# A change to a kernel

A Trainium2 kernel in Tile. Each change is traced through the code before it is run; then its result is given, and at the end why.

## The inputs

From the reference program:

~~~python
kernel_name = 'mk_conv_preact_d2_conv_nchw96_fb47f2'
~~~

The reference program's inputs, by name, type and shape:

~~~text
x: float32 [8, 96, 128, 128]
L0_conv_W_is: float32 [384, 96, 1, 3]
L0_conv_b_is: float32 [384]
L0_conv_W_ss: float32 [384, 96, 3]
L0_conv_b_ss: float32 [384]
L1_conv_dec_filters: float32 [384, 1, 6, 6]
L1_conv_rec_w: float32 [96, 4, 6, 6]
L1_conv_ln_w: float32 [96]
L1_conv_ln_b: float32 [96]
L1_conv_se_w1: float32 [18, 288]
L1_conv_se_b1: float32 [18]
L1_conv_se_w2: float32 [288, 18]
L1_conv_se_b2: float32 [288]
L1_conv_in_proj_w: float32 [384, 96]
L1_conv_conv_w: float32 [192, 1, 3, 3]
L1_conv_conv_b: float32 [192]
L1_conv_x_proj_w: float32 [4, 38, 192]
L1_conv_dt_w: float32 [4, 192, 6]
L1_conv_dt_b: float32 [4, 192]
L1_conv_A_logs: float32 [768, 16]
L1_conv_Ds: float32 [768]
L1_conv_out_norm_w: float32 [192]
L1_conv_out_norm_b: float32 [192]
L1_conv_out_proj_w: float32 [96, 192]
~~~

## The kernel

This version passes the check below. Parts that the changes do not touch are left out, as marked.

~~~python
from contextlib import ExitStack
import concourse.bass as bass
import concourse.tile as tile
from concourse import mybir
from concourse._compat import with_exitstack
F32 = mybir.dt.float32
AF = mybir.ActivationFunctionType
ALU = mybir.AluOpType
AX = mybir.AxisListType
PSUM = bass.MemoryType.PSUM
DRAM = bass.MemoryType.DRAM
B, C, H, W = 8, 96, 128, 128
H2, W2 = H // 2, W // 2
L = H2 * W2
DI = 192
NS = 16
NG = 3
RB = 4
# ... lines 19 to 21 left out
CH = 512
NCHK = L // CH
GN = 2
NSHORT = 12
# ... lines 26 to 48 left out
def forward_kernel(ctx: ExitStack, tc: tile.TileContext, i, out):
# ... lines 50 to 70 left out
    with ExitStack() as s:
        wp = s.enter_context(tc.tile_pool(name="l0w", bufs=1))
        blk = s.enter_context(tc.tile_pool(name="l0blk", bufs=2))
# ... lines 74 to 82 left out
        def place(lanes, chunk, src):
            for m in range(3):
                nc.sync.dma_start(wq[lanes, chunk, m, 0:96], src[:, m, :])
                nc.sync.dma_start(wq[lanes, chunk, m, 96:128], src[:, 3, 32 * m:32 * m + 32])
# ... lines 87 to 105 left out
        for k in range(NBLK):
            xb = blk.tile([128, B, RB * W], F32, name="xb")
# ... lines 108 to 112 left out
        with tc.tile_pool(name="gn0ps", bufs=2, space=PSUM) as ps:
# ... lines 114 to 126 left out
        ps = s.enter_context(tc.tile_pool(name="l0ps", bufs=2, space=PSUM))
        for k in range(NBLK):
            rows = slice(k * RB, (k + 1) * RB)
            xb = blk.tile([128, B, RB * W], F32, name="xb")
# ... lines 131 to 173 left out
            for r in range(RB):
                at = [((r + 2) % 4, k + (r + 2) // 4)]
# ... lines 176 to 184 left out
        with tc.tile_pool(name="gn1ps", bufs=2, space=PSUM) as pn:
# ... lines 186 to 194 left out
    with ExitStack() as s:
        wp = s.enter_context(tc.tile_pool(name="bw", bufs=1))
# ... lines 197 to 207 left out
        with tc.tile_pool(name="setup", bufs=1) as su, tc.tile_pool(name="setps", bufs=1, space=PSUM) as sps:
            cm = su.tile([C, 2, 2], F32, name="cm")
            nc.vector.tensor_reduce(cm, cen, AX.X, ALU.add)
            nc.vector.tensor_scalar_mul(cm, cm, -1.0 / C)
            nc.vector.tensor_tensor(cen, cen, cm.unsqueeze(3).to_broadcast([C, 2, 2, C]), ALU.add)
# ... lines 213 to 225 left out
            for px in range(2):
                for q in range(4):
                    for hf in range(2):
                        nc.sync.dma_start(
                            wl[64 * px + 16 * q:64 * px + 16 * q + 16, hf].rearrange("p g y x f -> p (g y x f)"),
                            i["dec"][64 * px + 32 * (q % 2) + 16 * hf:64 * px + 32 * (q % 2) + 16 * hf + 16, :])
            nc.vector.memset(w8, 0.0)
            for px in range(2):
                for p2 in range(2):
                    ln = slice(64 * px + 32 * p2, 64 * px + 32 * p2 + 32)
# ... lines 236 to 242 left out
            nc.sync.dma_start(zrow, ww[:, 0, 0:W2])
# ... lines 244 to 252 left out
            for oy in range(2):
                ln = slice(64 * oy, 64 * oy + 64)
                for p2 in range(2):
                    for ty in range(2):
                        y = 2 * ty + oy - p2
                        if 0 <= y <= 2:
                            for hf in range(2):
                                for px in range(2):
                                    nc.vector.tensor_copy(w8[ln, :, hf, ty, :, 4 * px + 2 * p2:4 * px + 2 * p2 + 2],
                                                          wl[ln, hf, :, y, :, 2 * px:2 * px + 2])
# ... lines 263 to 284 left out
        sg = s.enter_context(tc.tile_pool(name="bsg", bufs=NSHORT))
        io = s.enter_context(tc.tile_pool(name="bio", bufs=2))
        bcp = s.enter_context(tc.tile_pool(name="bbc", bufs=6))
        sp = s.enter_context(tc.tile_pool(name="bs", bufs=2))
        psh = s.enter_context(tc.tile_pool(name="bpsh", bufs=2, space=PSUM))
        psy = s.enter_context(tc.tile_pool(name="bpsy", bufs=1, space=PSUM))
        ps = s.enter_context(tc.tile_pool(name="bps", bufs=3, space=PSUM))
        def short(name):
            return sg.tile([128, 512], F32, name=name, tag="short")
        xw = wp.tile([128, 2, 2, 128], F32, name="xw")
        nc.vector.memset(xw, 0.0)
        for odr in range(2):
            bc0, dt0 = (0, 64) if odr == 0 else (64, 0)
            for kk in range(2):
                k = odr + 2 * kk
                for part_i, (d0, m) in enumerate(((0, 128), (128, 64))):
                    for t in range(2):
                        for j in range(GN):
                            nc.sync.dma_start(
                                xw[0:m, odr, part_i, bc0 + 32 * kk + GN * t + j:bc0 + 32 * kk + 32:2 * GN],
                                i["xprojT"][d0:d0 + m, k, 6 + NS * t + j:6 + NS * t + NS:GN])
                    nc.sync.dma_start(xw[0:m, odr, part_i, dt0 + 32 * kk:dt0 + 32 * kk + 6],
                                      i["xprojT"][d0:d0 + m, k, 0:6])
# ... lines 308 to 330 left out
        on = wp.tile([128, 128], F32, name="on")
        nc.vector.memset(on, 1.0 / DI)
        ceny = wp.tile([128, 2, DI], F32, name="ceny")
        nc.vector.memset(ceny, 0.0)
        for part_i, (d0, m) in enumerate(parts):
            nc.sync.dma_start(ceny[0:m, part_i, d0:d0 + m], i["ident"][0:m, 0:m])
        nc.vector.tensor_scalar_add(ceny, ceny, -1.0 / DI)
        nc.sync.dma_start(ceny[64:128, 1, :], ceny[0:64, 1, :])
        cend = wp.tile([128, 2, DI], F32, name="cend")
# ... lines 340 to 346 stand in the diff
            nc.vector.tensor_reduce(dsum[0:m, part_i:part_i + 1], dsk[0:m, part_i, :], AX.X, ALU.add)
# ... lines 348 to 356 stand in the diff
        b1 = wp.tile([18, 1], F32, name="b1")
        nc.sync.dma_start(b1, i["se_b1"])
        w2 = wp.tile([18, GW, 128], F32, name="w2")
        nc.vector.memset(w2, 0.0)
        b2n = wp.tile([128, GW], F32, name="b2n")
        nc.vector.memset(b2n, 1e4)
        for oy in range(2):
            for f in range(3):
                for hf in range(2):
# ... lines 366 to 369 left out
        nc.vector.tensor_scalar_mul(w1, w1, 1.0 / L)
        nc.vector.tensor_scalar_mul(b2n, b2n, -1.0)
        xps = [wp.tile([C + 1, 18, W2 + 2], F32, name=f"xp{t}") for t in range(2)]
        for t in xps:
            nc.vector.memset(t, 0.0)
            nc.vector.memset(t[C:C + 1, :, 1:W2 + 1], 1.0)
        turn_u = wp.tile([128, W2, TURN], F32, name="turn_u")
# ... lines 377 to 380 left out
        tc.no_sync_barrier()
        pinned = {}
        seen = [len(tc.nc.cur_bb.bb.instructions)]
        def pin():
            traced = tc.nc.cur_bb.bb.instructions
            for ins in traced[seen[0]:]:
                prev = pinned.get(ins.engine)
                if prev is not None:
                    tc.add_manual_dep(ins, prev.name, mybir.DependencyInfo(
# ... lines 390 to 395 stand in the diff
                self.due, self.rank, self.gen, self.after = due, due - urgent, gen, list(after)
                self.take, self.give = take, give
# ... lines 398 to 409 stand in the diff
            return all(free[r] >= names.count(r) for r in names)
        def write(left, engines):
            moved = True
            able = [job for job in jobs if job.started or
                    job.due <= now[0] and job.slot <= at_slot[0] and all(a.done and a.at < now[0] for a in job.after)]
            while moved:
                moved = False
                for job in able:
                    if job.done:
                        continue
                    if not job.started:
                        if not takes(job.take):
                            continue
                        for r in job.take:
                            free[r] -= 1
                        job.started = True
                        job.advance(now[0] - 99)
                        job.at = now[0] - 99
                    while not job.done:
                        eng, us, wait, take, give = job.next
                        if eng not in engines or now[0] < job.at + (wait if wait < 3 else 2 * wait) or not takes(take):
# ... lines 431 to 434 left out
                        for r in take:
                            free[r] -= 1
                        held = give
                        job.advance(now[0])
                        for r in held:
                            free[r] += 1
                        moved = True
                    if job.done:
                        jobs.remove(job)
        def add(due, gen, after=(), take=(), give=(), urgent=0, slot=-1):
            job = Job(due, gen, after, take, give, urgent, slot)
            jobs.append(job)
            jobs.sort(key=lambda j: j.rank)
            return job
        EARLY, LATE = ("SP", "PE", "ACT"), ("DVE", "POOL")
        BANK, SHORT, NONE = ("bank",), ("short",), ()
        def hasten(job):
            if not job.done and job.rank > -1e9:
                job.due, job.rank = min(job.due, now[0]), -1e9
# ... lines 454 to 459 stand in the diff
            while not all(j.done for j in until):
                big = dict(SP=1e9, PE=1e9, ACT=1e9, DVE=1e9, POOL=1e9)
                write(dict(big), EARLY)
                write(dict(big), LATE)
                now[0] += 1
                pin()
        def analysis(b, begin, end):
            part = io.tile([96, GW, H2 // 16], F32, name="part")
            llss, us, made, was = {}, {}, {}, {}
            NJ = H2 // 16
            def due(j, o=0.0):
                return begin + (end - begin) * (j + o) / (NJ + 1)
            def bands(j, g):
                yield "SP", 0, 0, NONE, NONE
                if g % 3 == 0:
                    llss[j, g // 3] = short("lls")
                lls = llss[j, g // 3]
                wa = io.tile([128, 6, 128], F32, name="wa")
                nc.sync.dma_start(wa.rearrange("p t c -> p (t c)"), wa_d[:, 6 * 128 * g:6 * 128 * g + 6 * 128])
                raw = io.tile([128, 9, W], F32, name="raw")
                for px in range(2):
                    nc.sync.dma_start(raw[64 * px:64 * px + 64],
                                      x1_d[b, g, :, :, 8 * j:8 * j + 9, :].rearrange("q c t w -> (q c) t w"))
                for px in range(2):
                    yield "ACT", 1.15, (3 if px == 0 else 0), (("ph",) if px == 0 else NONE), (("raw",) if px else NONE)
                    if px == 0:
                        ph = io.tile([128, 9, W2 + 2], F32, name="ph")
                    p = slice(64 * px, 64 * px + 64)
                    nc.scalar.activation(ph[p, :, 1:W2 + 1], raw[p, :, px::2], AF.Identity,
                                         scale=scr[p, g, b:b + 1], bias=bir[p, g, b:b + 1])
                    a, z = (2, W2) if px == 0 else (1, W2 - 1)
                    nc.scalar.copy(ph[p, :, 0:W2 + 2:W2 + 1], ph[p, :, a:z + 1:z - a])
                for ty in range(2):
                    for tx in range(3):
                        yield "PE", 0.87, (1 if ty == tx == 0 else 0), (BANK if ty == tx == 0 else NONE), NONE
                        if ty == tx == 0:
                            pd = ps.tile([128, 8, W2], F32, name="pd", tag="mm")
                        nc.tensor.matmul(pd, wa[:, 3 * ty + tx, :], ph[:, ty:ty + 8, tx:tx + W2],
                                         start=(ty == tx == 0), stop=(ty == 1 and tx == 2))
                yield "ACT", 0.75, 2, NONE, NONE
                pdf = pd.rearrange("p r w -> p (r w)")
                his = short("his")
                nc.scalar.activation(his[0:96], pdf[0:96], AF.Copy, accum_out=part[:, g, j:j + 1])
                yield "ACT", 0.9, 0, NONE, BANK + ("ph", "wa")
                nc.scalar.copy(lls[32 * (g % 3):32 * (g % 3) + 32], pdf[96:128])
                nc.scalar.dma_start(hi_d[b][g, :, 512 * j:512 * j + 512], his[0:96])
            def norm(j, oy):
                yield "PE", 1.72, 1, BANK, NONE
                pm = ps.tile([C, 512], F32, name="pm", tag="mm")
# ... lines 509 to 511 left out
                sq = short("sq")
                nc.scalar.activation(sq[0:C], pm, AF.Square)
                yield "DVE", 0.68, 2, NONE, BANK
                xc = short("xc")
                nc.vector.tensor_copy(xc[0:C], pm)
                yield "PE", 0.86, 1, BANK, NONE
                pv = ps.tile([C, 512], F32, name="pv", tag="mm")
# ... lines 519 to 522 left out
                yield "DVE", 0.8, 2, NONE, BANK
                xp, other = xps[j % 2], xps[(j + 1) % 2]
                x3, v3 = (t.rearrange("p (r w) -> p r w", w=W2) for t in (xc[0:C], pv))
                nc.vector.tensor_mul(xp[0:C, 1 + oy:17 + oy:2, 1:W2 + 1], x3, v3)
                r, k, inside = (0, 0, j > 0) if oy == 0 else (17, 7, j < NJ - 1)
                nc.gpsimd.memset(xp[C:C + 1, r, 1:W2 + 1], 1.0 if inside else 0.0)
                if inside:
                    nc.vector.tensor_mul(other[0:C, 17 - r, 1:W2 + 1], x3[:, k], v3[:, k])
                else:
                    nc.gpsimd.memset(xp[0:C, r, :], 0.0)
            def silu(pre, name):
                yield "ACT", 0.62, 2, NONE, NONE
                e = short("e")
# ... lines 536 to 539 left out
                yield "DVE", 0.68, 2, NONE, BANK
                made[name] = short(name)
                nc.vector.tensor_mul(made[name], pre, e)
            def project(j, part_i):
                d0, m = parts[part_i]
                xp, r = xps[j // 2 % 2], j % 2 * 8
                pc = None
                for tap in range(9):
                    yield "PE", 0.87, (1 if tap == 0 else 0), (BANK if tap == 0 else NONE), NONE
                    if tap == 0:
                        pc = ps.tile([128, 8, W2], F32, name="pc", tag="mm")
                    ty, tx = divmod(tap, 3)
                    nc.tensor.matmul(pc, wc[:, tap, d0:d0 + 128], xp[:, r + ty:r + ty + 8, tx:tx + W2],
                                     start=(tap == 0), stop=(tap == 8))
                yield from silu(pc.rearrange("p r w -> p (r w)"), f"u{j}{part_i}")
                u = made[f"u{j}{part_i}"]
                yield "ACT", 1.45, 2, NONE, NONE
                hl = 8 * j % TURN
                turn = (turn_u if part_i == 0 else turn_r)[0:m, :, hl:hl + 8]
                nc.scalar.copy(turn.rearrange("p w h -> p h w"), u[0:m].rearrange("p (h w) -> p h w", w=W2))
                nc.scalar.dma_start(u_d[b][0, d0:d0 + m, 512 * j:512 * j + 512], u[0:m])
                if part_i == 1:
                    yield "SP", 0, 0, NONE, NONE
                    nc.sync.dma_start(sz_d[b][128:192, 512 * j:512 * j + 512], u[64:128])
            def gate(j):
                yield "PE", 0.86, 1, BANK, NONE
                pz = ps.tile([128, 8, W2], F32, name="pz", tag="mm")
                r = j % 2 * 8
                nc.tensor.matmul(pz, winT, xps[j // 2 % 2][:, r + 1:r + 9, 1:W2 + 1], start=True, stop=True)
# ... lines 569 to 571 left out
            def x_proj(odr, rhs, at):
                bp, dp = (slice(0, 64), slice(64, 128)) if odr == 0 else (slice(64, 128), slice(0, 64))
                yield "PE", 1.72, 1, BANK, NONE
                px = ps.tile([128, 512], F32, name="px", tag="mm")
                for part_i, (d0, m) in enumerate(parts):
                    nc.tensor.matmul(px, xw[0:m, odr, part_i, :], rhs[part_i], start=(part_i == 0), stop=(part_i == 1))
                yield "ACT", 0.68, 2, NONE, BANK
                bcs = short("bcs")
                nc.scalar.activation(bcs, px, AF.Identity, bias=onecol[:, odr:odr + 1])
                yield "ACT", 1.0, 0, NONE, NONE
                for dst, src in ((bc_d[b][odr], bcs[bp.start:bp.start + 32]),
                                 (bc_d[b][odr + 2], bcs[bp.start + 32:bp.start + 64]),
                                 (dt_d[b][dp], bcs[dp])):
                    nc.scalar.dma_start(at(dst), src if odr == 0 else src.rearrange("p (w h) -> p w h", h=TURN))
# ... lines 586 to 601 left out
            def attention():
                yield "DVE", 0.15, 2, NONE, NONE
                pooled = io.tile([96, GW], F32, name="pooled")
                nc.vector.tensor_reduce(pooled, part, AX.X, ALU.add)
                yield "PE", 0.9, 1, BANK, NONE
                p1 = ps.tile([18, 1], F32, name="p1", tag="mm")
                for g in range(GW):
                    nc.tensor.matmul(p1, w1[:, g, :], pooled[:, g:g + 1], start=(g == 0), stop=(g == GW - 1))
                yield "ACT", 0.25, 2, NONE, BANK
                hs = io.tile([18, 1], F32, name="hs")
                nc.scalar.activation(hs, p1, AF.Relu, bias=b1)
                for g in range(GW):
                    yield "PE", 0.2, 1, BANK, NONE
                    p2 = ps.tile([128, 1], F32, name="p2", tag="mm")
                    nc.tensor.matmul(p2, w2[:, g, :], hs, start=True, stop=True)
                    yield "ACT", 0.7, 2, NONE, BANK
                    at = attn[:, g, b:b + 1]
                    nc.scalar.activation(at, p2, AF.Exp, scale=-1.0, bias=b2n[:, g:g + 1])
                    nc.scalar.activation(at, at, AF.Ln, bias=1.0)
                    nc.scalar.activation(at, at, AF.Exp, scale=-1.0)
            def put(at, gen, **more):
                return add(at, gen, urgent=60, **more)
            ends, last_bands = [], []
            normed, rows, old = {}, {}, []
            def conv(j):
                nonlocal old
                at = lambda o: due(j // 2 + 1, 0.5 * (j % 2) + 0.5 * o + 0.25)
                first = list(old)
                seen = [*normed[j // 2], *(normed[j // 2 + 1] if j % 2 and j // 2 + 1 < NJ else [])]
                pr = [put(at(0.3 * q), project(j, q), after=[*seen, *first], take=SHORT * 2, give=SHORT)
                      for q in range(2)]
                gt = put(at(0.2), gate(j), after=normed[j // 2], take=SHORT * 2, give=SHORT * 2)
                rd = put(at(0.6), rows_done(j), after=pr, take=SHORT, give=SHORT * 3)
                rows[j] = [*pr, gt]
                ends.extend([*pr, gt, rd])
                if j % 2:
                    group = [*rows[j - 1], *rows[j]]
                    td = put(at(0.62), turned(j // 2), after=group)
                    cl = [put(at(0.65 + 0.1 * c), columns(j // 2, c), after=group, take=SHORT, give=SHORT)
# ... lines 641 to 643 left out
            for j in range(NJ):
                bd = []
                for g in range(GW):
                    bd.append(put(due(j, 0.16 * g), bands(j, g), after=[bd[g - g % 3]] if g % 3 else [],
                                  take=SHORT * (1 if g % 3 else 2) + ("raw", "wa"), give=SHORT))
                last_bands.extend(bd)
                before = [t for k in (2 * j - 4, 2 * j - 3) for t in rows.get(k, ())]
                n0 = put(due(j + 1), norm(j, 0), after=[*bd, *before, *(normed[j - 1] if j else [])],
                         take=SHORT * 2, give=SHORT * 2)
                n1 = put(due(j + 1, 0.05), norm(j, 1), after=[*bd, *before, n0, *rows.get(2 * j - 2, ())], take=SHORT * 2, give=SHORT * 4)
                normed[j] = [n0, n1]
                if j > 0:
                    conv(2 * j - 1)
# ... lines 657 to 667 stand in the diff
                    nc.scalar.activation(wgs[g][:, t:t + 3], wgs[g][:, t:t + 3], AF.Copy, scale=attn[:, g, b:b + 1])
# ... lines 669 to 675 stand in the diff
                    nc.sync.dma_start(ph[:, 0, :], zrow)
                if j == H2 // 16 - 1:
                    nc.sync.dma_start(ph[:, 8, :], zrow)
                for oy in range(2):
                    m0, m1 = max(8 * j - 1 + oy, 0), min(8 * j + 8 + oy, H2 // 2)
                    t = m0 - (8 * j - 1 + oy)
                    p = 64 * oy
# ... lines 683 to 705 stand in the diff
                for q in range(4):
# ... lines 707 to 719 stand in the diff
                y, t, u, z = (short(n) for n in ("yo", "to", "uo", "zo"))
                for tile_o, src in ((y, y_d[b][0]), (t, y_d[b][1]), (u, u_d[b][0]), (z, sz_d[b])):
                    nc.sync.dma_start(tile_o, src[0:128, o])
                yt, uz = short("yt"), short("uz")
                for tile_o, lower, upper in ((yt, y_d[b][0], y_d[b][1]), (uz, u_d[b][0], sz_d[b])):
                    nc.sync.dma_start(tile_o[0:64], lower[128:192, o])
                    nc.sync.dma_start(tile_o[64:128], upper[128:192, o])
                terms = ((0, 128, ceny, y), (0, 128, ceny, t), (0, 128, cend, u), (1, 128, ceny, yt), (1, 64, cend, uz))
                sq, g, zs = (t, yt), (u, y), (z, uz[64:128])
                pf = [None, None]
                for part_i, (d0, m) in enumerate(parts):
                    for n, (k_i, k, weights, rhs) in enumerate(terms):
                        yield "PE", 0.86, (3 if part_i == n == 0 else 0), (BANK if n == 0 else NONE), NONE
                        if n == 0:
                            pf[part_i] = ps.tile([m, 512], F32, name="pf", tag="mm")
                        nc.tensor.matmul(pf[part_i], weights[0:k, k_i, d0:d0 + m], rhs[0:k],
                                         start=(n == 0), stop=(n == len(terms) - 1))
                for part_i, (d0, m) in enumerate(parts):
                    yield "ACT", 0.6, (2 if part_i == 0 else 0), NONE, NONE
                    nc.scalar.activation(sq[part_i][0:m], pf[part_i], AF.Square)
                for part_i, (d0, m) in enumerate(parts):
                    yield "DVE", 0.68, (2 if part_i == 0 else 0), NONE, BANK
                    nc.vector.tensor_mul(g[part_i][0:m], pf[part_i], zs[part_i][0:m])
                yield "PE", 1.72, 1, BANK, NONE
                pv = ps.tile([C, 512], F32, name="pv", tag="mm")
                for part_i, (d0, m) in enumerate(parts):
                    nc.tensor.matmul(pv, on[0:m, 0:C], sq[part_i][0:m], start=(part_i == 0), stop=(part_i == 1))
                yield "ACT", 1.3, 2, NONE, BANK
# ... lines 748 to 750 left out
                yield "PE", 1.72, 0, BANK, NONE
                po = ps.tile([C, 512], F32, name="po", tag="mm")
                for part_i, (d0, m) in enumerate(parts):
                    nc.tensor.matmul(po, wow[0:m, part_i, 0, :], g[part_i][0:m],
                                     start=(part_i == 0), stop=(part_i == 1))
                yield "DVE", 0.68, 2, NONE, BANK
                nc.vector.tensor_mul(lo[0:C], po, rs[0:C])
                yield "PE", 1.72, 1, BANK, NONE
                pq = ps.tile([C, 512], F32, name="pq", tag="mm")
                for part_i, (d0, m) in enumerate(parts):
                    nc.tensor.matmul(pq, wow[128 - m:128, part_i, 1, :], zs[part_i],
                                     start=(part_i == 0), stop=(part_i == 1))
                yield "DVE", 0.68, 2, NONE, BANK
                nc.vector.tensor_add(lo[0:C], pq, lo[0:C])
                yield "SP", 0, 2, NONE, NONE
# ... lines 766 to 772 stand in the diff
        chunks = [(b, p, c) for b in range(B) for p, c in order]
        PASS = NS // GN // 2
        SLOTS = 6 * PASS
        IMAGE = (2 * SLOTS - 6) * len(order)
        total = SLOTS * len(chunks)
        NBLOCKS = 2 * PASS * len(chunks)
        def place(s):
            ci, slot = divmod(s, SLOTS)
            r, q, k = slot // (3 * PASS), slot // PASS % 3, slot % PASS
            return ci, r, q, 2 * PASS * ci + PASS * r + k, GN * (PASS * r + k)
        def edges(ci):
            return (0, CH - 1) if chunks[ci][1] == 0 else (CH - 1, 0)
# ... lines 785 to 789 left out
        def load_dt(ci):
            b, p, c = chunks[ci]
            yield "SP", 0, 0, NONE, NONE
            dts[ci] = sp.tile([128, CH], F32, name="dt", bufs=1)
            nc.sync.dma_start(dts[ci], dt_d[b][:, c * CH:(c + 1) * CH])
        def softplus(ci, q):
            b, p, c = chunks[ci]
            cs = slice(c * CH, (c + 1) * CH)
            yield "SP", 0, 0, NONE, NONE
            du = sp.tile([128, CH], F32, name="du", bufs=5)
# ... lines 800 to 802 left out
            yield "PE", 0.86, 4, BANK, (("dt",) if q == 2 else NONE)
            pt = ps.tile([128, CH], F32, name="pt", tag="mm")
            nc.tensor.matmul(pt, dw[:, p, q, :], dts[ci], start=True, stop=True)
            yield "ACT", 0.62, 2, NONE, NONE
            dl = sp.tile([128, CH], F32, name="dl", bufs=5)
            nc.scalar.activation(dl, pt, AF.Abs)
            yield "ACT", 1.24, 0, NONE, NONE
            nc.scalar.activation(dl, dl, AF.Exp, scale=-1.0)
            nc.scalar.activation(dl, dl, AF.Ln, bias=1.0)
            yield "DVE", 0.68, 2, NONE, BANK
            nc.vector.scalar_tensor_tensor(dl, pt, 0.0, dl, ALU.max, ALU.add)
            yield "POOL", 1.28, 2, NONE, NONE
            nc.gpsimd.tensor_mul(du, du, dl)
            inputs[ci, q] = [dl, du, None]
        def border(ci, q):
# ... lines 818 to 820 left out
            dl = inputs[ci, q][0]
            if not is_first(ci):
                ac = inputs[ci, q][2] = sp.tile([128, NS], F32, name="ac", bufs=6)
                nc.scalar.activation(ac, av[:, p, q, :], AF.Exp, scale=dl[:, e0:e0 + 1])
# ... lines 825 to 827 left out
            nc.gpsimd.memset(dl[:, e0:e0 + 1], 1e30)
        ready = {}
        def prepare(ci, q, after=()):
            start = {0: 3, 1: 8, 2: 2 * PASS * 2 + 1}[q] + SLOTS * (ci - 1)
            sf = add(now0[0] + halves(start), softplus(ci, q), [*after, dt_job[ci]], take=("dl",), urgent=1000)
            at = SLOTS * (ci - 1) + 3 * PASS + PASS * (q + 1) + 1
            ready[ci, q] = add(now0[0], border(ci, q), [sf], urgent=1500, slot=at if ci else -1)
        bcts, xbs, das, pys, sums, parts_y = {}, {}, {}, {}, {}, {}
        def load_bc(k, cols):
            if k < NBLOCKS:
# ... lines 838 to 844 stand in the diff
                                      bc_d[b][2 * p + h0, n0:n0 + GN, c * CH:c * CH + CH].unsqueeze(0)
                                      .to_broadcast([64, GN, CH]))
        def product(s):
            if s < total:
                ci, r, q, k, n0 = place(s)
                if not ready[ci, q].done:
                    drain([ready[ci, q]])
                dl, du, ac = inputs[ci, q]
                xb = xbs[s] = sp.tile([128, GN, CH], F32, name="xb", bufs=6)
                nc.gpsimd.tensor_mul(xb, du.unsqueeze(1).to_broadcast([128, GN, CH]), bcts[k, 0])
                if ac is not None:
                    e0 = edges(ci)[0]
                    nc.gpsimd.tensor_add(xb[:, :, e0], xb[:, :, e0], ac[:, n0:n0 + GN])
        def decay(s, j):
            if s < total:
                ci, r, q, k, n0 = place(s)
                p = chunks[ci][1]
                if j == 0:
                    das[s] = psh.tile([128, GN, CH], F32, name="da")
                nc.scalar.activation(das[s][:, j], inputs[ci, q][0], AF.Exp, scale=av[:, p, q, n0 + j:n0 + j + 1])
        def by_pool(s):
            return s % PASS == 0
        def halves(s):
            return 2 * s - (s + PASS - 1) // PASS
        def scan(s):
            st = 1 if chunks[s // SLOTS][1] == 0 else -1
            da, xb, h = (t.rearrange("p j l -> p (j l)")[:, ::st]
                         for t in (das[s], xbs[s], xbs[s] if by_pool(s) else das[s]))
            nc.vector.tensor_tensor_scan(h, da, xb, 0.0, ALU.mult, ALU.add)
        def add_up(s):
# ... lines 875 to 877 left out
            ci, r, q, k, n0 = place(s)
            key = ci, r, q
            start = key not in pys
            if start:
                pys[key] = psy.tile([128, CH], F32, name="py")
            for j in range(GN):
                for t in range(CH // 128):
                    nc.tensor.matmul(pys[key][:, 128 * t:128 * t + 128], hc[:, j, 128 * t:128 * t + 128],
                                     ident, is_transpose=True, skip_group_check=True,
                                     start=(start and j == 0 and t == 0),
                                     stop=(s % PASS == PASS - 1 and j == GN - 1 and t == CH // 128 - 1))
            if r == 1 and s % PASS == PASS - 2:
                for y in parts_y.pop((ci, q)):
                    nc.tensor.matmul(pys[key], ident, y, start=False, stop=False, skip_group_check=True)
                if chunks[ci][1] == 1:
                    free["yf"] += 1
        stored, back, quarter, turns, flushed, ys = {}, {}, [], [], [], []
        def y_store(b, c, q, y):
            yield "ACT", 0.34, 0, NONE, NONE
            nc.scalar.dma_start(yf_d[b][:, q, c * CH:(c + 1) * CH], y)
        def y_out(b, c, q, y):
            yield "PE", 0.7, 1, BANK, NONE
            pt = ps.tile([128, CH], F32, name="pt", tag="mm")
            for t in range(CH // 128):
                nc.tensor.matmul(pt[:, 128 * t:128 * t + 128], y[:, 128 * t:128 * t + 128], ident,
                                 is_transpose=True, skip_group_check=True, start=(t == 0),
                                 stop=(t == CH // 128 - 1))
            yield "ACT", 0.92, 2, NONE, NONE
            nc.scalar.copy(y[0:64], pt[0:64])
            nc.scalar.dma_start(y_d[b][0, 64 * q:64 * q + 64, c * CH:(c + 1) * CH], y[0:64])
            yield "ACT", 1.05, 0, NONE, BANK
            turn = (turn_y[64:128], turn_r[64:128], turn_y[0:64])[q]
            wl = CH // H2 * c % TURN
            nc.scalar.copy(turn[:, :, wl:wl + CH // H2].rearrange("d h w -> d w h"),
                           pt[64:128].rearrange("p (w h) -> p w h", h=H2))
        def flush(b, c):
            yield "ACT", 0.68, 2, NONE, NONE
            w0 = CH // H2 * c
            dst = y_d[b][1].rearrange("d (h w) -> d h w", w=W2)[:, :, w0:w0 + TURN]
# ... lines 917 to 920 left out
        def forward_sum(ci, b, c, q):
            yield "SP", 0, 0, NONE, NONE
            yf = sp.tile([128, CH], F32, name="yf")
            nc.sync.dma_start(yf, yf_d[b][:, q, c * CH:(c + 1) * CH])
            parts_y.setdefault((ci, q), []).append(yf)
        def evacuate(s):
            ci, r, q, _, _ = place(s)
            b, p, c = chunks[ci]
            py = pys.pop((ci, r, q))
            if r == 0:
                y = sp.tile([128, CH], F32, name="half", bufs=3)
                nc.scalar.copy(y, py)
                parts_y.setdefault((ci, q), []).append(y)
                return
            users = [y for y in ys[-2:-1] if not y.done]
            if users:
                drain(users)
            y = sp.tile([128, CH], F32, name="y", bufs=2)
            nc.scalar.copy(y, py)
            if p == 0:
                stored[b, c, q] = add(now[0], y_store(b, c, q, y), urgent=2000)
                ys.append(stored[b, c, q])
                return
            quarter.append(add(now[0], y_out(b, c, q, y), after=flushed[-1:], urgent=2000))
            turns.append(quarter[-1])
            ys.append(quarter[-1])
            if q == 2 and c * CH // H2 % TURN == 0:
                flushed.append(add(now[0], flush(b, c), after=list(quarter), urgent=2000))
                turns.append(flushed[-1])
                quarter.clear()
        now0, dt_job = [0], {}
        ends, att = analysis(0, 0, 0)
        dt_job[0] = add(0, load_dt(0), ends, take=("dt",), urgent=1000)
        for q in range(3):
            prepare(0, q, ends)
            hasten(ready[0, q])
        drain([*ends, att, *(ready[0, q] for q in range(3))])
        analysed = {0: (ends, att)}
# ... lines 959 to 964 stand in the diff
            decay(0, j)
        left = {}
        def background(**full):
            for eng, us in full.items():
                left[eng] = us + min(left.get(eng, 0), 0)
            write(left, EARLY)
            write(left, LATE)
            now[0] += 1
        for s in range(total):
            at_slot[0] = s
            ci, r, q, kb, n0 = place(s)
            b, p, c = chunks[ci]
            if by_pool(s - 3):
                add_up(s - 3)
            if not by_pool(s - 1):
                add_up(s - 1)
            if s and not by_pool(s - 1) and not is_last((s - 1) // SLOTS):
                pc, _, pq, _, pn = place(s - 1)
                nc.scalar.copy(carries[chunks[pc][0], chunks[pc][1]][:, pq, pn:pn + GN], das[s - 1][:, :, edges(pc)[1]])
# ... lines 984 to 994 stand in the diff
                    turns = []
                    if b + 1 < B:
                        analysed[b + 1] = analysis(b + 1, now[0] + 4, now[0] + 0.71 * IMAGE)
                if is_first(ci):
                    carries[b, p] = sp.tile([128, 3, NS], F32, name="carry")
                if ci + 1 < len(chunks):
                    after = analysed[b + 1][0] if step + 1 == len(order) else []
                    now0[0] = now[0] - halves(s)
# ... lines 1003 to 1012 stand in the diff
            background(SP=1e9, PE=1.1, ACT=0.9, DVE=0.7, POOL=1.3)
            scan(s)
            product(s + 3)
            xb = xbs.pop(s)
            if not pool:
                background(SP=1e9, PE=1.1, ACT=0.9, DVE=0.7, POOL=1.3)
                hc = sums[s] = sp.tile([128, GN, CH], F32, name="hc")
                nc.vector.tensor_mul(hc, das[s], bcts[kb, 1])
            else:
                made = s, xb
            if by_pool(s - 1):
                sp1, xb = made
                pc, _, pq, pk, pn = place(sp1)
                if not is_last(pc):
                    nc.gpsimd.tensor_copy(carries[chunks[pc][0], chunks[pc][1]][:, pq, pn:pn + GN], xb[:, :, edges(pc)[1]])
                nc.gpsimd.tensor_mul(xb, xb, bcts[pk, 1])
                sums[sp1] = xb
# ... lines 1030 to 1043 stand in the diff
    p = {k[8:]: v for k, v in a.items() if k.startswith("L1_conv_")}
    forder = [1, 2, 3, 0]
    lay = {"x": a["x"]}
    lay["wis"] = a["L0_conv_W_is"][:, :, 0, :2].reshape(3, 4, 32, C, 2).transpose(3, 4, 1, 0, 2).reshape(C, 2, 4, C)
    lay["wss"] = a["L0_conv_W_ss"].reshape(3, 4, 32, C, 3).transpose(3, 4, 1, 0, 2).reshape(C, 3, 4, C)
    lay["b_is"] = a["L0_conv_b_is"].reshape(3, 4, 32).transpose(0, 2, 1).reshape(C, 4)
    lay["b_ss"] = a["L0_conv_b_ss"].reshape(3, 4, 32).transpose(0, 2, 1).reshape(C, 4)
    lay["dec"] = (p["dec_filters"].reshape(NG, 32, 4, 3, 2, 3, 2)[:, :, forder]
                  .transpose(6, 4, 1, 0, 3, 5, 2).reshape(128, 27 * 4))
# ... lines 1053 to 1070 left out
    lay["woutT"] = p["out_proj_w"].T
# ... lines 1072 to 1081 left out
    return {k: np.ascontiguousarray(v) for k, v in lay.items()}
def kernel(**inputs):
# ... lines 1084 to 1087 left out
    aps = {k: nc.dram_tensor(f"in_{k}", v.shape, mybir.dt.from_np(v.dtype), kind="ExternalInput").ap()
           for k, v in arrays.items()}
    out = nc.dram_tensor("out_0", (B, C, H, W), F32, kind="ExternalOutput").ap()
    with tile.TileContext(nc) as tc:
        forward_kernel(tc, aps, out)
    r = run_bass_kernel_spmd(nc, [{f"in_{k}": v for k, v in arrays.items()}], core_ids=[0])
    return r.results[0]["out_0"]
~~~

## The check

Each version is built for the chip and then run in the instruction-level simulator with its race detector on. The run must end, and the outputs must be finite and agree with the reference within bounds. A version can fail by a data race, a semaphore race, a deadlock, NaN or inf, wrong values, a read of memory that it has not written, or a refusal by the build. The simulator fills memory that was never written with NaN and refuses most reads of bytes that still belong to an earlier tile. Tile gives a tile its slot at its first write; tiles of one tag take their slots in the order in which the code first writes them, while other ready work may be reordered; a deadlock over slots is found when the kernel is built. The race detector takes semaphore waits and drains, with what follows from them, as order. Queue order serves between TensorE's matmuls and transposes, except in the row-tile case below; on another engine it does not order a compute instruction's write after an earlier compute instruction's read, whatever the distance. It also counts as data races, when nothing orders them, two engines on one PSUM bank and 32-partition quadrant, reads included; two matmuls from different row tiles of one tiling mode into one bank and quadrant; and two Pool instructions in which different Q7 cores both read or both write the same 16 partitions, the cores being counted from each operand's start partition. A wait on an engine's compute instruction covers its earlier compute instructions. Most reads of SBUF or PSUM bytes last written under another tensor's name are refused, padding included.

## Change 1, to the kernel above

~~~diff
--- before.py
+++ after.py
@@ -340,7 +340,6 @@
         dsk = wp.tile([128, 2, 4], F32, name="dsk")
         dsum = wp.tile([128, 2], F32, name="dsum")
         onw = wp.tile([128, 2, 2], F32, name="onw")
-        wo = wp.tile([128, 2, C], F32, name="wo")
         wow = wp.tile([128, 2, 2, C], F32, name="wow")
         for part_i, (d0, m) in enumerate(parts):
             nc.sync.dma_start(dsk[0:m, part_i, :], i["DsT"][d0:d0 + m, :])
@@ -348,9 +347,9 @@
             nc.vector.tensor_scalar_mul(cend[0:m, part_i, :], ceny[0:m, part_i, :], dsum[0:m, part_i:part_i + 1])
             nc.sync.dma_start(onw[0:m, part_i, 0:1], i["out_norm_w"][d0:d0 + m, :])
             nc.sync.dma_start(onw[0:m, part_i, 1:2], i["out_norm_b"][d0:d0 + m, :])
-            nc.sync.dma_start(wo[0:m, part_i, :], i["woutT"][d0:d0 + m, :])
             for j in range(2):
-                nc.vector.tensor_scalar_mul(wow[0:m, part_i, j, :], wo[0:m, part_i, :],
+                nc.sync.dma_start(wow[0:m, part_i, j, :], i["woutT"][d0:d0 + m, :])
+                nc.vector.tensor_scalar_mul(wow[0:m, part_i, j, :], wow[0:m, part_i, j, :],
                                             onw[0:m, part_i, j:j + 1])
         nc.sync.dma_start(wow[64:128, 1, 1, :], wow[0:64, 1, 1, :])
         w1 = wp.tile([96, GW, 18], F32, name="w1")
@@ -390,6 +389,7 @@
                         mybir.DependencyClass.NoSync, mybir.DependencyReason.DATA), reason="order of the slots")
                 pinned[ins.engine] = ins
             seen[0] = len(traced)
+        lates = {}
         class Job:
             def __init__(self, due, gen, after=(), take=(), give=(), urgent=0, slot=-1):
                 self.slot = slot
@@ -398,12 +398,13 @@
                 self.started, self.done, self.at = False, False, 0
             def advance(self, now):
                 self.at = now
+                if now>2000 and now<5000 and next(iter([1])): lates.setdefault(self.gen.__name__,[]).append(now-self.due)
                 self.next = next(self.gen, None)
                 if self.next is None:
                     self.done = True
                     for r in self.give:
                         free[r] += 1
-        free = dict(bank=3, short=NSHORT, raw=2, ph=2, wa=2, yf=2, dl=5, dt=1)
+        free = dict(scan_raw=5, scan_ph=4, wide=2, bank=3, short=NSHORT, raw=2, ph=2, wa=2, yf=2, dl=5, dt=1)
         jobs = []
         now, at_slot = [0], [-1]
         def takes(names):
@@ -454,6 +455,7 @@
                 for a in job.after:
                     hasten(a)
         def drain(until):
+            print('drain', now, at_slot, [(j.gen.__name__, j.due, j.next[0] if j.started and not j.done else None,  [(a.gen.__name__,a.due) for a in j.after if not a.done]) for j in until if not j.done][:4], free)
             for job in until:
                 hasten(job)
             jobs.sort(key=lambda j: j.rank)
@@ -657,11 +659,18 @@
                 conv(2 * j)
             conv(2 * NJ - 1)
             return ends, put(due(NJ), attention(), after=last_bands)
-        def synthesis(b, begin, end, after):
-            wgs = {}
+        def synthesis(b, begin, end, after, rows=None):
+            wgs, last = {}, rows is not None
+            def io_tile(shape, name, other):
+                if not last:
+                    return io.tile(shape, F32, name=name, bufs=1 if name == "wg" else 2)
+                n = shape[1] * shape[2]
+                t = sp.tile([128, GN, CH], F32, name="xb", bufs=6) if other == "xb" else \
+                    bcp.tile([128, GN, CH], F32, name=other, bufs=5 if other == "bt" else 6)
+                return t.rearrange("p j l -> p (j l)")[:, 0:n].rearrange("p (r w) -> p r w", w=shape[2])
             def weights(g):
                 yield "SP", 0, 0, NONE, NONE
-                wgs[g] = io.tile([128, 6, 128], F32, name="wg")
+                wgs[g] = io_tile([128, 6, 128], "wg", "ct")
                 nc.sync.dma_start(wgs[g].rearrange("p t c -> p (t c)"), wr_d[:, 6 * 128 * g:6 * 128 * g + 6 * 128])
                 for t in range(0, 6, 3):
                     yield "ACT", 0.61, (4 if t == 0 else 0), NONE, NONE
@@ -669,7 +678,7 @@
             def block(g, j):
                 cs = slice(16 * g, 16 * g + 16)
                 yield "SP", 0, 0, NONE, NONE
-                ph = (io.tile([128, 9, W2 + 2], F32, name="ph").rearrange("p r w -> p (r w)")
+                ph = (io_tile([128, 9, W2 + 2], "ph", "bt").rearrange("p r w -> p (r w)")
                       [:, 0:9 * W2].rearrange("p (r w) -> p r w", w=W2))
                 llv = ll_d[b][cs].rearrange("c (m two w) -> c m two w", two=2, w=W2)
                 if j == 0:
@@ -683,23 +692,24 @@
                     nc.sync.dma_start(ph[p:p + 48, t:t + m1 - m0].rearrange("p r w -> p (r w)"),
                                       hi_d[b][g, 48 - 48 * oy:96 - 48 * oy, m0 * W2:m1 * W2])
                     nc.sync.dma_start(ph[p + 48:p + 64, t:t + m1 - m0], llv[:, m0:m1, 1 - oy, :])
-                xr = io.tile([128, 9, W], F32, name="raw")[0:64, 0:8]
+                xr = io_tile([128, 9 if not last else 8, W], "raw", "xb")[0:64, 0:8]
                 for k in range(2):
                     nc.sync.dma_start(xr[32 * k:32 * k + 32], x1_d[b, g, 2 - 2 * k:4 - 2 * k, :, 8 * j + k:8 * j + k + 8, :]
                                       .rearrange("q c t w -> (q c) t w"))
-                pd = None
+                pd, bank = None, ("wide",) if last and j % 2 else BANK
                 for k, ty in enumerate((0, 1)):
                     for tx in (1, 0, 2):
                         first = k == 0 and tx == 1
-                        yield "PE", 0.87, (3 if first else 0), (BANK if first else NONE), NONE
+                        yield "PE", 0.87, (3 if first else 0), (bank if first else NONE), NONE
                         if first:
-                            pd = ps.tile([128, 8, W2], F32, name="pd", tag="mm")
+                            pd = ps.tile([128, 8, W2], F32, name="pd", tag="mm") if bank == BANK else \
+                                psh.tile([128, GN, CH], F32, name="da")[:, 0].rearrange("p (r w) -> p r w", w=W2)
                         c0, c1 = max(1 - tx, 0), min(W2 + 1 - tx, W2)
                         nc.tensor.matmul(pd[:, :, c0:c1], wgs[g][:, 3 * ty + tx, :],
                                          ph[:, ty:ty + 8, c0 + tx - 1:c1 + tx - 1],
                                          start=(k == 0 and tx == 1), stop=(k == 1 and tx == 2))
                 for px in range(2):
-                    yield "DVE", 0.68, (1 if px == 0 else 0), NONE, (BANK + ("ph",) if px else NONE)
+                    yield "DVE", 0.68, (1 if px == 0 else 0), NONE, (bank + held[1:] if px else NONE)
                     v = xr[:, :, px::2]
                     nc.vector.tensor_add(v, v, pd[64 * px:64 * px + 64])
                 yield "SP", 0, 2, NONE, NONE
@@ -707,13 +717,16 @@
                     nc.sync.dma_start(out[b][cs, 32 * j + q:32 * j + 32:4, :], xr[16 * q:16 * q + 16])
             nb = H2 // 16
             done, wt = [], {}
+            held = ("scan_raw", "scan_ph") if last else ("raw", "ph")
             for g in range(GW):
                 at = lambda j: begin + (end - begin) * (nb * g + j) / (nb * GW)
-                wt[g] = add(at(-2), weights(g), after=[*after, *(done[-2 * nb:-nb] if g > 1 else [])])
+                wt[g] = add(at(-2), weights(g), after=[*after, *(done[-5 * nb:-4 * nb] if last else done[-nb:])])
                 for j in range(nb):
-                    done.append(add(at(j), block(g, j), after=[*after, wt[g]], take=("raw", "ph"), give=("raw",)))
+                    done.append(add(at(j), block(g, j), after=[*after, wt[g], *(rows[max(2 * j - 1, 0):2 * j + 3] if last else [])],
+                                    take=held, give=held[:1]))
             return done
         def output(b, begin, end, after):
+            last = b == B - 1
             def block(j):
                 o = slice(512 * j, 512 * j + 512)
                 yield "SP", 0, 0, NONE, NONE
@@ -766,7 +779,7 @@
                 nc.sync.dma_start(ll_d[b][:, o], lo[0:C])
             done = []
             for j in range(L // 512):
-                done.append(add(begin + (end - begin) * j / (L // 512), block(j), after=[*after, *done[-1:]], urgent=300,
+                done.append(add(begin + (end - begin) * j / (L // 512), block(j), after=[*after, *(done[-2:-1] if last else done[-1:])], urgent=300,
                                 take=SHORT * 6, give=SHORT * 6))
             return done
         order = [(p, c) for p in range(2) for c in (range(NCHK) if p == 0 else reversed(range(NCHK)))]
@@ -838,7 +851,7 @@
                 (b, p, c), n0 = chunks[k // (2 * PASS)], GN * (k % (2 * PASS))
                 if not all(j.done for j in analysed[b][0]):
                     drain(analysed[b][0])
-                t = bcts[k, cols] = bcp.tile([128, GN, CH], F32, name="bt" if cols == 0 else "ct", bufs=5)
+                t = bcts[k, cols] = bcp.tile([128, GN, CH], F32, name="bt" if cols == 0 else "ct", bufs=5 + cols)
                 n0 = 2 * n0 + GN * cols
                 for h0 in range(2):
                     nc.sync.dma_start(t[64 * h0:64 * h0 + 64],
@@ -959,6 +972,7 @@
         for k in range(5):
             load_bc(k, 0)
             load_bc(k, 1)
+        load_bc(5, 1)
         for s in range(3):
             product(s)
         for j in range(GN):
@@ -984,11 +998,12 @@
             das.pop(s - 1, None)
             for j in range(GN):
                 decay(s + 1, j)
-            if s and s % PASS == 0:
-                evacuate(s - 1)
+            if s > PASS and s % PASS == 1:
+                evacuate(s - 2)
             slot, step = s % SLOTS, ci % len(order)
             if slot == 0:
                 if step == 0:
+                    print(b, now, s, len(jobs), [(j.gen.__name__,j.due) for j in jobs[:5]])
                     if b > 0:
                         outs = output(b - 1, now[0] + 4, now[0] + 0.25 * IMAGE, turns)
                         synthesis(b - 1, now[0] + 0.2 * IMAGE, now[0] + 0.97 * IMAGE, [*outs, analysed[b - 1][1]])
@@ -1003,10 +1018,10 @@
                     dt_job[ci + 1] = add(now[0], load_dt(ci + 1), after, take=("dt",), urgent=1000)
                     for t in range(3):
                         prepare(ci + 1, t, after)
-                if p == 1:
-                    back[ci] = [add(now[0] + 2 * (8 + PASS * t), forward_sum(ci, b, c, t), after=[stored[b, c, t]],
-                                    take=("yf",), urgent=1000)
-                                for t in range(3)]
+            if slot == 2 and p == 1:
+                back[ci] = [add(now[0] + 2 * (6 + PASS * t), forward_sum(ci, b, c, t), after=[stored[b, c, t]],
+                                take=("yf",), urgent=1000)
+                            for t in range(3)]
             if p == 1 and r == 1 and slot % PASS == 0 and not back[ci][q].done:
                 drain([back[ci][q]])
             pool = by_pool(s)
@@ -1030,14 +1045,15 @@
             if place(s + 2)[2] == 2:
                 load_bc(place(s + 2)[3] + 5, 0)
             if s > 1 and place(s - 2)[2] == 2:
-                load_bc(place(s - 2)[3] + 5, 1)
+                load_bc(place(s - 2)[3] + 6, 1)
             if r == 1 and slot % PASS == PASS - 1:
                 free["dl"] += 1
             pin()
         add_up(total - 1)
         evacuate(total - 1)
+        print({k:(round(sum(v)/len(v)),round(max(v))) for k,v in lates.items()})
         outs = output(B - 1, now[0], now[0], turns)
-        drain(synthesis(B - 1, now[0], now[0], [*outs, analysed[B - 1][1]]))
+        drain(synthesis(B - 1, now[0], now[0], [analysed[B - 1][1]], outs))
 def _layouts(inp):
     import numpy as np
     a = {k: np.asarray(v) for k, v in inp.items()}
~~~

### Trace

1. Hunks in order.
 - `wo` is removed; `woutT` lands in `wow` directly and is scaled in place.
 - `lates` bookkeeping and prints are added.
 - `free` gains `scan_raw=5, scan_ph=4, wide=2`.
 - `synthesis` gets `rows`/`io_tile`. Tag `wg` drops to one buffer. The last image borrows tags `xb`, `bt`, `ct` and PSUM tag `da`.
 - `output` chains on `done[-2:-1]` for the last image.
 - Tag `ct` grows to 6 buffers, with one extra preload and offset `+ 6`.
 - `evacuate` moves from `s % PASS == 0` to `s % PASS == 1`.
 - `forward_sum` jobs are created at slot 2.
 - The final `synthesis` call receives `outs` as `rows`.

2. `wow`. Does the in-place scale read unwritten bytes? The DMA fills `wow[0:m, part_i, j, :]` in the line before, and the multiply uses the same region. Its scalar `onw` is loaded earlier. Both inputs start at partition 0. For `part_i=1`, the copy to `wow[64:128, 1, 1, :]` still comes after the loop. Closed; Tile orders DMA and VectorE.

3. Bookkeeping. `self.gen.__name__` exists on generators. The print in `drain` reads `j.next[0]` only for a started, unfinished job, where `next` is a tuple. `lates` is defined before any `advance`. No instruction is emitted.

4. SBUF growth. `ct` adds 2*512*4 = 4096 B, `wg` gives back 6*128*4 = 3072 B, and `wo` gives back 2*96*4 = 768 B. The net is +256 B per partition. The total cannot be formed from the printed lines.

5. `wg` with one buffer. Can weights(g) claim the slot while group g-1 still has matmuls to write? `after=done[-nb:]` with nb = 4 requires all four blocks of group g-1. For g=0 of the next image, the start is after that image's outputs, while the earlier synthesis is due to end by 0.97. Slack remains; nothing printed shows a cycle.

6. Borrowed tiles for the last image. `raw` needs 8*128 = 1024 floats, `ph` 9*66 = 594 and `wg` 768, against 1024 per tile. Buffer counts 6, 5 and 6 match the other calls on those tags. `scan_raw` 5 and `scan_ph` 4 stay below the slots. `wide` 2 matches two `da` slots of two banks each, with the matmuls using bank 0 of the pair. The first matmul, `tx == 1`, covers columns 0 to 63 with `start`. The Trainium skill (PSUM page) says one output must fit one bank; 8*64*4 = 2048 B does.

7. `rows[max(2 * j - 1, 0):2 * j + 3]`. Block j reads `ll` rows 16j-1 to 16j+16. Output blocks hold 8 rows each, so blocks 2j-1 to 2j+2 are needed, and the slice is exactly that. Closed.

8. `ct` schedule. Preloads cover k = 0..5 and then `+ 6`. The load at s follows slot s-2's last use of block k, six tiles rotating. Each tile's readers are written before its slot is reused.

9. `evacuate` and `py`, with PASS = 4. Does the one `psy` slot get a new tile before the copy? At s=4, `add_up(3)` finishes the key. At s=5, `evacuate(3)` runs; there `add_up(2)` and `add_up(4)` are both skipped. The new key first appears in `add_up(5)` at s=6. The slot order holds.

10. `evacuate` also appends jobs to `turns`. Who consumes that list? At `slot == 0`, `step == 0`, `b > 0`: `outs = output(b - 1, now[0] + 4, ..., turns)`, then `turns = []`. Before the change, the same iteration had already run `evacuate(s - 1)`, so the last y_out and the last flush of image b-1 were in `turns`. Now s % 4 = 0 at that point, so `evacuate(s - 2)` runs one iteration later. The last quarter (p=1, c=0, q=2) and its flush are appended to the next image's list. `output(b - 1)` no longer waits for them.

11. Does time order them anyway? Let now = N at that slot 0. Slot 0 is a pool slot with one `background`, so slot 1 starts at N+1 and adds y_out there. Its PE step is written at N+1. The first ACT step (0.92 us, wait 2) comes at N+3. The ACT allowance is 0.9 with no positive carry, so the second ACT step (1.05 us) comes at about N+4, if the omitted budget test stops on an exhausted allowance.
 The flush has the y_outs as `after`, with `a.at < now[0]`, so it is written at N+5 at the earliest. Output block 0 is due at N+4, and its remaining predecessors were evacuated at N-6 or before. The six shorts it takes are available, since the current image's analysis has finished. SP has 1e9 of allowance. So its loads are written at N+4.

12. Which bytes? That SP step issues `y_d[b][1]` rows 0:128 and `upper[128:192]`, columns 0:512 in h-major order, 8 rows of 64 columns. The flush writes `y_d[b][1]` at w0 = 0 for TURN columns, across every h. Block 0 therefore reads w = 0..TURN-1 before any write of that region is in the program. Tile takes these two accesses in program order, so the later flush becomes a write after the read, and no wait repairs it.

13. What do those bytes hold? For b-1 = 0, no earlier image has written `y_d`. The DRAM declaration is among the lines left out, but the first image has no predecessor in any case. The check fills unwritten memory with NaN. The loaded `t` and `yt` go into `nc.tensor.matmul(pf...)`, so NaN spreads through the mean-centering sum to `lo`, `ll_d` and `out`.

14. `forward_sum` at slot 2. `stored[b, c, t]` comes from p=0 evacuations. The tightest case is p=1's first chunk, c = 7, whose stored q=2 entry is made at slot 1. Slot 2 is after it, so the lookup finds its key. The addition is used from r == 1 on. Closed.

15. Weighing. The tile borrowing, `ct` rotation and `py` reuse hold. The `turns` handover misses the last quarter and flush of each image but the last. By the counts, block 0 loads about one half-slot before the flush is written. The first consequence is unwritten DRAM read for image 0, expected to show as NaN in the arithmetic. A refusal of the read itself is the nearest alternative, and stale finite values are a further one if the DRAM is filled otherwise.

Verdict before the run: it produces NaN or inf (chance of passing: 7 in 100).

### Result

The version produced NaN or inf.

~~~text
NonfiniteError: y_d0_116 has 16384 nan elements, 25%
~~~

## Trying a fix

Steps 10 to 13 found this fault. The message names image 0's `y_d0_116`; 16384 of a 128 by 512 load is 25%, which matches the missing last flush if TURN is likely 16. `output(b - 1)` must receive `turns` after slot 1's `evacuate(s - 2)`, so its creation and the reset move there.

~~~diff
--- before.py
+++ after.py
@@ -1005,8 +1005,4 @@
                 if step == 0:
                     print(b, now, s, len(jobs), [(j.gen.__name__,j.due) for j in jobs[:5]])
-                    if b > 0:
-                        outs = output(b - 1, now[0] + 4, now[0] + 0.25 * IMAGE, turns)
-                        synthesis(b - 1, now[0] + 0.2 * IMAGE, now[0] + 0.97 * IMAGE, [*outs, analysed[b - 1][1]])
-                    turns = []
                     if b + 1 < B:
                         analysed[b + 1] = analysis(b + 1, now[0] + 4, now[0] + 0.71 * IMAGE)
@@ -1019,4 +1015,9 @@
                     for t in range(3):
                         prepare(ci + 1, t, after)
+            if slot == 1 and step == 0:
+                if b > 0:
+                    outs = output(b - 1, now[0] + 4, now[0] + 0.25 * IMAGE, turns)
+                    synthesis(b - 1, now[0] + 0.2 * IMAGE, now[0] + 0.97 * IMAGE, [*outs, analysed[b - 1][1]])
+                turns = []
             if slot == 2 and p == 1:
                 back[ci] = [add(now[0] + 2 * (6 + PASS * t), forward_sum(ci, b, c, t), after=[stored[b, c, t]],
~~~

At slot 1 `evacuate` runs first, so the last `y_out` and flush are in `turns` before `output` takes it and before the reset. Every `y_d` load is then written after its stores. The output jobs are created about one step later, and no buffer count changes. The remaining risk is a fault in the last image's borrowed tiles, or a slot order shifted by the new job times, which the NaN could have hidden. Chance of passing: 86 in 100.

The patched version passed the check.

The run bears out that `output` needs the list that slot 1's `evacuate` completes; the patch cures the fault, and was not run on a chip. The value of `TURN` stands in lines left out: 16 of 64 columns would give the 25% of the message, and the order of the load and the flush does not rest on it. It gives up nothing of the change: the `output` and `synthesis` jobs are only created one slot later. Creating them at `slot == 2` would serve as well. The borrowed tiles and the `ct` rotation passed only together, so no run tested either alone.

## Why change 1 failed

The rule comes from the code: beyond its own earlier blocks, `output` waits only for the jobs in the list passed to it, and Tile keeps program order for accesses to the same bytes, so a load that is issued before the store of its bytes has no wait that could help it.

Before the change, `evacuate(s - 1)` ran at the same `slot == 0`, ahead of the line that hands `turns` over, so the list already held the last `y_out` and its `flush`.

A chip would run the same order and read whatever the DRAM held, giving wrong results; this is not only an objection of the checker.

The trace in hindsight. Steps 10 to 12 decided it, and they hold. The one-tick margin in step 11 rested on the left-out budget lines, as the step says; the result settles that the load came first. Step 13 named image 0 and NaN correctly, though the message catches it at `y_d0_116` rather than only further on. The space total that step 4 left open and the borrowed tiles of step 6 stand unchanged in the patched version, which passed.

To carry over. When the creation of jobs is moved later in a hand-written schedule, check each place that snapshots or clears the list they are appended to, since a consumer given the earlier list no longer waits for them.
